# A change to a kernel

A Trainium2 kernel in raw Bass. Each change is traced through the code before it is run; then its result is given, and at the end why.

## The inputs

The reference program's inputs, by name, type and shape:

~~~text
x: float32 [128, 64, 256]
adj: float32 [64, 64]
L0_gnn_Wg0: float32 [256, 256]
L0_gnn_bg0: float32 [256]
L0_gnn_Wg1: float32 [256, 256]
L0_gnn_bg1: float32 [256]
L0_gnn_Wih: float32 [4, 1024, 256]
L0_gnn_Whh: float32 [4, 1024, 256]
L0_gnn_bih: float32 [4, 1024]
L0_gnn_bhh: float32 [4, 1024]
L1_gnn_W1: float32 [256, 512]
L1_gnn_W2: float32 [512, 1024]
L1_gnn_W3: float32 [1024, 256]
L2_gnn_W1: float32 [256, 128]
L2_gnn_b1: float32 [128]
L2_gnn_W2: float32 [128, 256]
L2_gnn_b2: float32 [256]
L3_gnn_W_lin: float32 [256, 256]
L3_gnn_W_val: float32 [256, 256]
L3_gnn_a: float32 [4, 64]
L3_gnn_W_out: float32 [256, 256]
L3_gnn_src: int32 [512]
L3_gnn_dst: int32 [512]
~~~

## The kernel

This version passes the check below. Parts that the changes do not touch are left out, as marked.

~~~python
from contextlib import ExitStack
import concourse.bass as bass
from concourse import mybir
ALU = mybir.AluOpType
ACT = mybir.ActivationFunctionType
F32 = mybir.dt.float32
BF16 = mybir.dt.bfloat16
I32 = mybir.dt.int32
AX_X = mybir.AxisListType.X
BATCH, T, D = 128, 64, 256
P = 128
GB = 16
NGRP = BATCH // GB
GT = GB * T
TILES = GT // P
HALF = TILES // 2
HN = HALF * P
EDGES = 512
HEADS = 4
# ... lines 20 to 24 left out
def prepare(nc, dram, keep):
    N = T
    with ExitStack() as ctx:
        def sb(name, shape, dt=F32):
            return ctx.enter_context(nc.sbuf_tensor(name, shape, dt))
        def sem(name):
            return ctx.enter_context(nc.semaphore(name))
        ps = ctx.enter_context(nc.psum_tensor("ps_prep", [P, 8, 512], F32))
# ... lines 33 to 38 left out
        ident = keep["ident"]
        ones = sb("ones", [N, P])
# ... lines 41 to 84 left out
        made = sem("consts_made")
# ... lines 86 to 101 left out
        def _(sp):
            for half in range(2):
                rows = slice(half * N, half * N + N)
# ... lines 105 to 145 left out
        def _(dve):
            done = [0]
            def link(ins):
                done[0] += 1
                ins.then_inc(link_s, 1)
                dve.wait_ge(link_s, done[0])
# ... lines 152 to 193 left out
            link(v.tensor_tensor(w["bias"][:, :], w["bias"][:, :], w["bih"][:, :], ALU.add))
# ... lines 195 to 198 left out
            STEP = 24
            with dve.Fori(0, steps_k) as k:
                base = dve.snap(k * STEP)
# ... lines 202 to 274 left out
            PER = CHAIN + 8
            with dve.Fori(0, PASSES) as it:
                base = dve.snap(it * PER)
# ... lines 278 to 413 left out
            bdu, bdut = keep["bd_U"], keep["bd_UT"]
            link(v.memset(bdu[:, :], 0.0))
            link(v.memset(bdut[:, :], 0.0))
            for half in range(2):
                r = slice(half * N, half * N + N)
                link(v.tensor_copy(bdu[r, r], ps[r, 6, 0:N]))
                link(v.tensor_copy(bdut[r, r], ps[r, 6, N:2 * N]))
def col(ap):
# ... lines 422 to 441 stand in the diff
    for p in range(2, MAX_SKIP + 1):
        units += [(p, 0, step, fc) for step in range(p) for fc in range(2)]
    return units
UNITS = lstm_units()
FIRST_UNIT = {p: min(u for u, x in enumerate(UNITS) if x[0] == p) for p in range(1, MAX_SKIP + 1)}
def gates_of(step):
    return (0, 2, 3) if step == 0 else (0, 2, 1, 3)
def f_count(u):
    return sum(1 for x in UNITS[:u] if x[2] > 0)
def windows(buf, kc, p, tile, step):
    if p == 1:
        return buf[:, kc, tile * 512:(tile + 1) * 512]
# ... lines 454 to 460 left out
def layers_0_1(nc, dram, keep):
    with ExitStack() as ctx:
        def sb(name, shape, dt=F32):
            return ctx.enter_context(nc.sbuf_tensor(name, shape, dt))
        def sem(name):
            return ctx.enter_context(nc.semaphore(name))
        w = keep["w"]
        ps = ctx.enter_context(nc.psum_tensor("ps_a", [P, 8, 512], F32))
        X = sb("a_x", [P, TILES, D])
        XR = sb("a_xr", [P, TILES, D])
        AXT = sb("a_axt", [P, 2, GT])
        Y = sb("a_y", [P, TILES, D])
        arena = sb("a_arena", [P, 16384])
        H1T = arena[:, 0:2048].rearrange("p (c n) -> p c n", c=2)
        HT = arena[:, 2048:4096].rearrange("p (c n) -> p c n", c=2)
        HB = arena[:, 4096:6144].rearrange("p (c n) -> p c n", c=2)
# ... lines 477 to 483 left out
        stats = sb("a_stats", [P, HALF, 6])
        mv = sb("a_mv", [P, HALF, 2])
        var = sb("a_var", [P, HALF])
        rstd = sb("a_rstd", [P, HALF])
        mhalf = sb("a_mhalf", [P, HALF])
        ident, bda, bdw = keep["ident"], keep["bd_adjT"], keep["bd_wT"]
        x_in = sem("x_loaded")
# ... lines 491 to 501 left out
        x1_sb = sem("x1_sb")
# ... lines 503 to 507 left out
        x2_ps, x2_sb = sem("x2_ps"), sem("x2_sb")
        var_ready, rstd_ready = sem("var_ready"), sem("rstd_ready")
        stored = sem("x2_stored")
        dve_passed = sem("a_dve_passed")
        own = sem("dve_own")
# ... lines 513 to 515 left out
        LN_CALLS = 4
        block = ctx.enter_context(nc.Block())
        @block.sync
        def _(sp):
            src = dram["x"].rearrange("(g t p) d -> g p t d", p=P, t=TILES)
            dst = dram["x2"].rearrange("(g t p) d -> g p t d", p=P, t=TILES)
# ... lines 522 to 538 left out
        def _(pe):
            mm = nc.tensor.matmul
# ... lines 541 to 547 left out
            with pe.Fori(0, NGRP) as i:
# ... lines 549 to 573 left out
                for u, (p, tile, step, fc) in enumerate(UNITS):
# ... lines 575 to 578 left out
                    src = HT if p == 1 else HB
# ... lines 580 to 646 left out
        def _(act):
            a = nc.scalar.activation
            keep["weights_wait"](act)
            with act.Fori(0, NGRP) as i:
# ... lines 651 to 677 left out
                for h in range(2):
                    act.wait_ge(s1_ps, i * 2 + (h + 1))
                    a(S1[:, 4 * h:4 * h + 4, :], ps[:, 4 * h:4 * h + 4, :], ACT.Relu).then_inc(s1_sb, 1)
                for h in range(2):
                    act.wait_ge(ws_ps, i * 2 + (h + 1))
                    a(WS[:, h, 0:2, :], ps[:, 4 * h:4 * h + 2, :], ACT.Copy).then_inc(ws_act, 1)
                for h in range(2):
                    for oc in range(0, 8, 2):
                        act.wait_ge(s2_ps, i * 16 + (8 * h + oc + 1))
                        a(S2[:, h, oc, :], ps[:, 4 * h + oc % 4, :], ACT.Relu).then_inc(s2_act, 1)
                for h in range(2):
                    act.wait_ge(y3_ps, i * 2 + (h + 1))
                    a(Y[:, 4 * h:4 * h + 4, :], ps[:, 4 * h:4 * h + 2, :], ACT.Copy).then_inc(y3_sb, 1)
        @block.vector
        def _(dve):
            v = nc.vector
            keep["weights_wait"](dve)
            per = keep["dve_links_a"]
            v.memset(var[:, :], 0.0).then_inc(x2_sb, 2)
# ... lines 697 to 703 stand in the diff
                    dve.wait_ge(own, turn + n_own[0])
                for h in range(2):
                    dve.wait_ge(y_ps, i * 2 + (h + 1))
                    v.tensor_tensor(Y[:, 4 * h:4 * h + 4, :],
                                    ps[:, 4 * h:4 * h + 2, :].rearrange("p b (t n) -> p (b t) n", n=D),
                                    across(w["bg1"], HALF), ALU.add).then_inc(y_sb, 1)
                for u, (p, tile, step, fc) in enumerate(UNITS):
# ... lines 711 to 714 left out
                    if step == 0:
# ... lines 716 to 722 left out
                    if last_step:
                        out = windows(HB, fc, p, tile, step)
                        if step > 0 and fc == 0:
                            dve.wait_ge(xpart, i * NF + (f_count(u) + 2))
                    else:
                        out = cells(HS[:, step % 2, fc, :], p)
                    dve.wait_ge(tc_sb, i * NU + (u + 1))
                    v.tensor_tensor(out, cells(g[3], p), cells(g[2], p), ALU.mult).then_inc(h_sb, 1)
                for h in range(2):
                    dve.wait_ge(ht_ps, i * 2 + (h + 1))
                    if h == 0:
                        keep["wait_stored"](dve, stored, i)
                    ins = v.tensor_tensor(XR[:, 4 * h:4 * h + 4, :], X[:, 4 * h:4 * h + 4, :],
# ... lines 736 to 743 stand in the diff
                for h in range(2):
                    for oc in range(1, 8, 2):
                        dve.wait_ge(s2_ps, i * 16 + (8 * h + oc + 1))
                        v.tensor_scalar(S2[:, h, oc, :], ps[:, 4 * h + oc % 4, :], 0.0, None, ALU.max)\
                            .then_inc(s2_dve, 1)
                for h in range(2):
                    dve.wait_ge(x2_ps, i * 2 + (h + 1))
# ... lines 751 to 758 stand in the diff
def layers_2_3(nc, dram, keep):
# ... lines 760 to 765 stand in the diff
        def sem(name):
            return ctx.enter_context(nc.semaphore(name))
        ps = ctx.enter_context(nc.psum_tensor("ps_b", [P, 8, 512], F32))
        ident, bdu, bdut = keep["ident"], keep["bd_U"], keep["bd_UT"]
        W1 = sb("b_W1", [P, 2, 128])
        b1 = sb("b_b1", [P, 1])
        W2 = sb("b_W2", [P, D])
# ... lines 773 to 779 stand in the diff
        src_f = sb("b_src_f", [P, EDGES])
        dst_f = sb("b_dst_f", [P, EDGES])
        ecol_i = sb("b_ecol_i", [P, 2, CH], I32)
        ecol = sb("b_ecol", [P, 2, CH])
        node_i = sb("b_node_i", [P, 1], I32)
        node = sb("b_node", [P, 1])
        col_i = sb("b_col_i", [P, P], I32)
        colm = sb("b_colm", [P, P])
        SRC = sb("b_src1h", [P, EDGES])
        DST = sb("b_dst1h", [P, EDGES])
# ... lines 790 to 813 stand in the diff
        PRO = sb("b_pro", [P, 2, CH, 8, N])
        PT = sb("b_pt", [P, 2, HEADS, N])
        YT = sb("b_yt", [P, 2, GT])
        stats = sb("b_stats", [P, HALF, 6])
        mv = sb("b_mv", [P, HALF, 2])
        var = sb("b_var", [P, HALF])
        rstd = sb("b_rstd", [P, HALF])
        mhalf = sb("b_mhalf", [P, HALF])
        w_in = sem("b_weights")
        const = sem("b_const")
        prep = sem("b_prep")
        aa_in, aa_ps, z_in, z_ps, loga_sb = sem("aa_in"), sem("aa_ps"), sem("z_in"), sem("z_ps"), sem("loga_sb")
        x_in = sem("b_x_loaded")
        ux_ps, ux_sb = sem("ux_ps"), sem("ux_sb")
        hid_ps, hid_sb = sem("hid_ps"), sem("hid_sb")
        o2_ps, o2_sb = sem("o2_ps"), sem("o2_sb")
        x3_ps, x3_sb = sem("x3_ps"), sem("x3_sb")
# ... lines 831 to 837 stand in the diff
                                                       sem("rg_ps"), sem("at_sb"))
        pro_sb, pt_ps, pt_sb, yt_ps, yt_sb = sem("pro_sb"), sem("pt_ps"), sem("pt_sb"), sem("yt_ps"), sem("yt_sb")
        fin_ps, fin_sb = sem("fin_ps"), sem("fin_sb")
        var_ready, rstd_ready = sem("b_var_ready"), sem("b_rstd_ready")
        stored = sem("out_stored")
        dve_passed, pe_passed = sem("b_dve_passed"), sem("b_pe_passed")
        own = sem("b_dve_own")
        LN_CALLS = 4
        block = ctx.enter_context(nc.Block())
        @block.sync
# ... lines 848 to 854 stand in the diff
                    .then_inc(w_in, 16)
            for q, name in enumerate(("src", "dst")):
                sp.dma_start(ecol_i[:, q, :], dram[name + "_col"]).then_inc(w_in, 16)
            sp.dma_start(adjT[:, :], dram["adjT"]).then_inc(w_in, 16)
            sp.dma_start(W1[:, :, :], dram["L2_W1"].rearrange("(c p) n -> p c n", p=P)).then_inc(w_in, 16)
            sp.dma_start(b1[:, :], dram["L2_b1"].rearrange("(p o) -> p o", o=1)).then_inc(w_in, 16)
            sp.dma_start(W2[:, :], dram["L2_W2"]).then_inc(w_in, 16)
            sp.dma_start(b2[:, :], dram["L2_b2"].rearrange("(o d) -> o d", o=1).to_broadcast([P, D])).then_inc(w_in, 16)
            for q, name in enumerate(("W_linT", "W_valT")):
                sp.dma_start(Wlv[:, :, q * D:(q + 1) * D], dram[name].rearrange("(c p) n -> p c n", p=P))\
                    .then_inc(w_in, 16)
            sp.dma_start(Wout[:, :, :], dram["W_outT"].rearrange("(c p) n -> p c n", p=P)).then_inc(w_in, 16)
# ... lines 867 to 882 stand in the diff
            g.memset(mhalf[:, :], -0.5).then_inc(const, 1)
            g.memset(ones[:, :], 1.0).then_inc(const, 1)
            g.memset(eps[:, :], 1e-8).then_inc(const, 1)
            g.memset(APAD[:, :, :], 0.0).then_inc(const, 1)
            g.iota(node_i[:, :], pattern=[[0, 1]], base=0, channel_multiplier=1).then_inc(const, 1)
            g.iota(col_i[:, :], pattern=[[0, 2], [1, N]], base=0, channel_multiplier=0).then_inc(const, 1)
            pool.wait_ge(const, 6)
            with pool.Fori(0, NGRP * LN_CALLS) as n:
                pool.wait_ge(var_ready, n + 1)
                g.tensor_tensor(rstd[:, :], var[:, :], mhalf[:, :], ALU.pow).then_inc(rstd_ready, 1)
        @block.tensor
        def _(pe):
            mm = nc.tensor.matmul
# ... lines 896 to 1068 stand in the diff
            done = [0]
            def made(ins):
                done[0] += 1
                ins.then_inc(prep, 1)
                dve.wait_ge(prep, done[0])
            dve.wait_ge(const, 6)
# ... lines 1075 to 1081 stand in the diff
            made(v.tensor_copy(ecol[:, :, :], ecol_i[:, :, :]))
# ... lines 1083 to 1149 stand in the diff
                            SRCT[:, c, :].rearrange("p (o n) -> p o n", o=1).to_broadcast([P, 8, N]),
# ... lines 1151 to 1164 stand in the diff
    dram = dict(x=x, adj=adj, adjT=adjT, L2_W1=L2_W1, L2_b1=L2_b1, L2_W2=L2_W2, L2_b2=L2_b2, W_linT=W_linT,
                W_valT=W_valT, W_outT=W_outT, a=a, src=src, dst=dst, src_col=src_col,
                dst_col=dst_col, out=out)
    dram["x2"] = nc.dram_tensor("x2_scratch", (BATCH * T, D), F32).ap()
    with ExitStack() as ctx:
        keep = {n: ctx.enter_context(nc.sbuf_tensor(n, [P, P], F32))
                for n in ("ident", "bd_adjT", "bd_wT", "bd_U", "bd_UT")}
        weights_in = ctx.enter_context(nc.semaphore("weights_in"))
        stored_credit = 0
        def wait_stored(eng, stored, i):
            eng.wait_ge(stored, i * 16 + 16)
        keep["wait_stored"] = wait_stored
        with ExitStack() as ctx_w:
            def sb(name, shape):
                return ctx_w.enter_context(nc.sbuf_tensor(name, shape, F32))
# ... lines 1180 to 1186 left out
            loads = [(w["bg0"][:, :], bg0.rearrange("(o d) -> o d", o=1)),
# ... lines 1188 to 1191 left out
                     (w["W1"][:, :, :], L1_W1.rearrange(by_rows, p=P)),
# ... lines 1193 to 1196 left out
            def load_weights(sp):
                for d, s in loads:
                    sp.dma_start(d, s).then_inc(weights_in, 16)
            keep["load_weights"] = load_weights
            keep["weights_wait"] = lambda eng: eng.wait_ge(weights_in, 16 * len(loads))
            keep["dve_links_a"] = LINKS_A
            prepare(nc, dram, keep)
            layers_0_1(nc, dram, keep)
# ... lines 1205 to 1211 stand in the diff
    import concourse.bacc as _bacc
    from concourse import mybir as _mybir
    from concourse.bass_utils import run_bass_kernel_spmd as _run
    i = {k: _np.asarray(v) for k, v in inputs.items()}
    def by_chunk(b):
        return b.reshape(MAX_SKIP, 8, P).transpose(2, 0, 1).reshape(P, MAX_SKIP * 8)
    laid = dict(
        x=i["x"].reshape(BATCH * T, D), adj=i["adj"], adjT=i["adj"].T, Wg0=i["L0_gnn_Wg0"], bg0=i["L0_gnn_bg0"],
# ... lines 1220 to 1224 left out
        dst=i["L3_gnn_dst"], src_col=i["L3_gnn_src"].reshape(-1, P).T, dst_col=i["L3_gnn_dst"].reshape(-1, P).T)
# ... lines 1226 to 1235 left out
~~~

## The check

Each version is built for the chip and then run in the instruction-level simulator with its race detector on. The run must end, and the outputs must be finite and agree with the reference within bounds. A version can fail by a data race, a semaphore race, a deadlock, NaN or inf, wrong values, a read of memory that it has not written, or a refusal by the build. The simulator fills memory that was never written with NaN and refuses most reads of bytes that still belong to an earlier tile. The race detector takes semaphore waits and drains, with what follows from them, as order. Queue order serves between TensorE's matmuls and transposes, except in the row-tile case below; on another engine it does not order a compute instruction's write after an earlier compute instruction's read, whatever the distance. It also counts as data races, when nothing orders them, two engines on one PSUM bank and 32-partition quadrant, reads included; two matmuls from different row tiles of one tiling mode into one bank and quadrant; and two Pool instructions in which different Q7 cores both read or both write the same 16 partitions, the cores being counted from each operand's start partition. A wait on an engine's compute instruction covers its earlier compute instructions. Most reads of SBUF or PSUM bytes last written under another tensor's name are refused, padding included.

## Change 1, to the kernel above

~~~diff
--- before.py
+++ after.py
@@ -422,20 +422,24 @@
     return ap.rearrange("p (n o) -> p n o", o=1)
 def settle(eng, passed):
     eng.sem_inc(passed, 1)
-def layer_norm(nc, eng, link, ln, half, src, dst, turn, stats, mv, var, rstd, var_ready, rstd_ready, passed):
+def at(turn, per, n):
+    j, k = turn
+    return add(j * (2 * per), k * per + n)
+def add(base, n):
+    return base + n
+def layer_norm(nc, eng, link, ln_value, rows, stats, mv, var, rstd, var_ready, rstd_ready, passed):
     v = nc.vector
     for t in range(HALF):
-        ins = v.bn_stats(stats[:, t, :], src[:, t, :])
+        ins = v.bn_stats(stats[:, t, :], rows[:, t, :])
     link(ins)
     settle(eng, passed)
     for t in range(HALF):
         ins = v.bn_aggr(mv[:, t, :], stats[:, t, :])
     link(ins)
     v.tensor_scalar(var[:, :], mv[:, :, 1], LN_EPS, None, ALU.add).then_inc(var_ready, 1)
-    eng.wait_ge(rstd_ready, turn * ln[1] + (ln[0] + 1))
-    ln[0] += 1
+    eng.wait_ge(rstd_ready, ln_value[0] + 1)
     for t in range(HALF):
-        ins = v.tensor_scalar(dst[:, t, :], src[:, t, :], mv[:, t, 0:1], rstd[:, t:t + 1], ALU.subtract, ALU.mult)
+        ins = v.tensor_scalar(rows[:, t, :], rows[:, t, :], mv[:, t, 0:1], rstd[:, t:t + 1], ALU.subtract, ALU.mult)
     return ins
 def lstm_units():
     units = [(1, tile, 0, fc) for tile in range(2) for fc in range(2)]
@@ -697,7 +701,6 @@
             with dve.Fori(0, NGRP) as i:
                 turn = dve.snap(i * per)
                 n_own = [0]
-                ln = [0, LN_CALLS]
                 def link(ins):
                     n_own[0] += 1
                     ins.then_inc(own, 1)
@@ -736,8 +739,8 @@
                                           ps[:, 4 * h:4 * h + 2, :].rearrange("p b (t n) -> p (b t) n", n=D),
                                           ALU.add)
                     link(ins)
-                    layer_norm(nc, dve, link, ln, h, XR[:, 4 * h:4 * h + 4, :], XR[:, 4 * h:4 * h + 4, :], i, stats,
-                               mv, var, rstd, var_ready, rstd_ready, dve_passed).then_inc(x1_sb, 1)
+                    layer_norm(nc, dve, link, [i * LN_CALLS + (0 + h)], XR[:, 4 * h:4 * h + 4, :], stats, mv, var,
+                               rstd, var_ready, rstd_ready, dve_passed).then_inc(x1_sb, 1)
                 for h in range(2):
                     dve.wait_ge(ws_ps, i * 2 + (h + 1))
                     v.tensor_copy(WS[:, h, 2:4, :], ps[:, 4 * h + 2:4 * h + 4, :]).then_inc(ws_dve, 1)
@@ -751,8 +754,8 @@
                     link(v.tensor_tensor(XR[:, 4 * h:4 * h + 4, :], XR[:, 4 * h:4 * h + 4, :],
                                          ps[:, 4 * h + 2:4 * h + 4, :].rearrange("p b (t n) -> p (b t) n", n=D),
                                          ALU.add))
-                    layer_norm(nc, dve, link, ln, h, XR[:, 4 * h:4 * h + 4, :], XR[:, 4 * h:4 * h + 4, :], i, stats,
-                               mv, var, rstd, var_ready, rstd_ready, dve_passed).then_inc(x2_sb, 1)
+                    layer_norm(nc, dve, link, [i * LN_CALLS + (2 + h)], XR[:, 4 * h:4 * h + 4, :], stats, mv, var,
+                               rstd, var_ready, rstd_ready, dve_passed).then_inc(x2_sb, 1)
                 assert n_own[0] == per, n_own[0]
 def across(row, n):
     return row[:, :].rearrange("p (o d) -> p o d", o=1).to_broadcast([P, n, D])
@@ -760,6 +763,7 @@
     N = T
     CH = EDGES // P
     ROWS = GB * HEADS
+    NH = N // 2
     with ExitStack() as ctx:
         def sb(name, shape, dt=F32):
             return ctx.enter_context(nc.sbuf_tensor(name, shape, dt))
@@ -773,7 +777,7 @@
         b2 = sb("b_b2", [P, D])
         Wlv = sb("b_Wlv", [P, 2, 2 * D])
         Wout = sb("b_Wout", [P, 2, D])
-        APAD = sb("b_apad", [P, 2, 2 * ROWS - HEADS])
+        APAD = sb("b_apad", [P, 2, ROWS - HEADS + P])
         adjT = sb("b_adjT", [N, N])
         src_i = sb("b_src_i", [P, EDGES], I32)
         dst_i = sb("b_dst_i", [P, EDGES], I32)
@@ -790,24 +794,26 @@
         GS = sb("b_gs", [P, EDGES])
         SRCT = sb("b_srcT", [P, CH, N])
         DSTT = sb("b_dstT", [P, CH, P])
-        NEG = sb("b_neg", [ROWS, N, EDGES], BF16)
-        LOGA = sb("b_loga", [ROWS, EDGES])
-        ones = sb("b_ones", [N, ROWS])
-        eps = sb("b_eps", [ROWS, 1])
+        SRClo = SRC[0:NH, :]
+        SRChi = sb("b_src1h_hi", [NH, EDGES])
+        NEG = sb("b_neg", [P, NH, EDGES], BF16)
+        LOGA = sb("b_loga", [P, EDGES])
+        ones = sb("b_ones", [N, P])
+        eps = sb("b_eps", [P, 1])
         X = sb("b_x", [P, TILES, D])
-        XR = sb("b_xr", [P, TILES, D])
+        XR2 = sb("b_xr", [P, 2, TILES, D])
         FT = sb("b_ft", [P, 2, GT])
         HT = sb("b_ht", [P, GT])
         Y = sb("b_y", [P, TILES, D])
-        QV = sb("b_qv", [P, TILES, 2 * D])
+        QV2 = sb("b_qv", [P, 2, TILES, 2 * D])
         ABS = sb("b_abs", [P, 2, EDGES])
         LR = sb("b_lrelu", [P, 2, 2, EDGES])
-        ES = sb("b_es", [ROWS, EDGES])
+        ES = sb("b_es", [P, EDGES])
         EX = sb("b_ex", [ROWS, EDGES])
         JUNK = 8
-        mjunk = sb("b_mjunk", [ROWS, JUNK, EDGES], BF16)
-        m = sb("b_m", [ROWS, N])
-        mT = sb("b_mT", [N, ROWS])
+        mjunk = sb("b_mjunk", [P, JUNK, EDGES], BF16)
+        m = sb("b_m", [P, NH])
+        mT = sb("b_mT", [NH, P])
         EXT = sb("b_ext", [P, CH, ROWS])
         RD = sb("b_rd", [N, ROWS])
         AT = sb("b_at", [P, CH, ROWS])
@@ -831,7 +837,7 @@
         xt_ps, xt_sb = sem("xt_ps"), sem("xt_sb")
         qv_ps, qv_sb = sem("qv_ps"), sem("qv_sb")
         pair_ps, abs_sb, lr_sb = sem("pair_ps"), sem("abs_sb"), sem("lr_sb")
-        score_ps = sem("score_ps")
+        score_ps, es_sb = sem("score_ps"), sem("es_sb")
         m_sb, mT_ps, mT_sb, mg_ps, d_sb, ex_sb = (sem("m_sb"), sem("mT_ps"), sem("mT_sb"), sem("mg_ps"), sem("d_sb"),
                                                   sem("ex_sb"))
         ext_ps, ext_sb, den_ps, rd_sb, rg_ps, at_sb = (sem("ext_ps"), sem("ext_sb"), sem("den_ps"), sem("rd_sb"),
@@ -848,7 +854,7 @@
         def _(sp):
             src = dram["x2"].rearrange("(g t p) d -> g p t d", p=P, t=TILES)
             dst = dram["out"].rearrange("(g t p) d -> g p t d", p=P, t=TILES)
-            sp.sem_inc(stored, 16)
+            sp.sem_inc(stored, 32)
             two = [(src_i, "src"), (dst_i, "dst")]
             for tile, name in two:
                 sp.dma_start(tile[:, :], dram[name].rearrange("(o e) -> o e", o=1).to_broadcast([P, EDGES]))\
@@ -867,16 +873,20 @@
             sp.wait_ge(const, 6)
             for head in range(HEADS):
                 c, s = head // 2, head % 2
-                sp.dma_start(APAD[s * N:(s + 1) * N, c, ROWS - HEADS + head:ROWS - HEADS + head + 1],
-                             dram["a"][head, :].rearrange("(f o) -> f o", o=1)).then_inc(w_in, 16)
+                for at in (ROWS - HEADS + head, 2 * ROWS - HEADS + head):
+                    sp.dma_start(APAD[s * N:(s + 1) * N, c, at:at + 1],
+                                 dram["a"][head, :].rearrange("(f o) -> f o", o=1)).then_inc(w_in, 16)
             sp.dma_start(X[:, :, :], src[0]).then_inc(x_in, 16)
             for g in range(NGRP):
                 if g + 1 < NGRP:
                     sp.wait_ge(x3_sb, 2 * (g + 1))
                     sp.dma_start(X[:, :, :], src[g + 1]).then_inc(x_in, 16)
-                sp.wait_ge(fin_sb, 2 * (g + 2))
-                sp.dma_start(dst[g], XR[:, :, :]).then_inc(stored, 16)
-            sp.wait_ge(stored, 16 * (NGRP + 1))
+                if g >= 1:
+                    sp.wait_ge(fin_sb, 2 * (g + 1))
+                    sp.dma_start(dst[g - 1], XR2[:, (g - 1) % 2, :, :]).then_inc(stored, 16)
+            sp.wait_ge(fin_sb, 2 * (NGRP + 1))
+            sp.dma_start(dst[NGRP - 1], XR2[:, (NGRP - 1) % 2, :, :]).then_inc(stored, 16)
+            sp.wait_ge(stored, 16 * (NGRP + 2))
         @block.gpsimd
         def _(pool):
             g = nc.gpsimd
@@ -896,173 +906,214 @@
             pe.wait_ge(aa_in, 1)
             mm(ps[0:N, 0, :], adjT[:, :], DST[0:N, :], start=True, stop=True).then_inc(aa_ps, 1)
             pe.wait_ge(z_in, 1)
-            mm(ps[0:ROWS, 1, :], ones[:, :], ES[0:N, :], start=True, stop=True).then_inc(z_ps, 1)
+            mm(ps[:, 1, :], ones[:, :], ES[0:N, :], start=True, stop=True).then_inc(z_ps, 1)
             pe.wait_ge(loga_sb, 1)
-            with pe.Fori(0, NGRP) as i:
-                pe.wait_ge(x_in, i * 16 + 16)
-                for h in range(2):
-                    if h == 1:
-                        pe.wait_ge(fin_sb, i * 2 + 2)
+            def spectral(turn, h, step):
+                if step == 0:
+                    pe.wait_ge(x_in, at(turn, 16, 16))
+                    if h == 0:
+                        pe.wait_ge(fin_sb, at(turn, 2, 0))
+                    else:
+                        pe.wait_ge(x3_sb, at(turn, 2, 1))
                     for c in range(2):
                         for t in range(HALF):
-                            last = mm(ps[:, 4 * h + c, t * P:(t + 1) * P], X[:, 4 * h + t, c * P:(c + 1) * P],
+                            last = mm(ps[:, 5 + c, t * P:(t + 1) * P], X[:, 4 * h + t, c * P:(c + 1) * P],
                                       bdu[:, :], start=True, stop=True)
                     last.then_inc(ux_ps, 1)
-                for h in range(2):
-                    pe.wait_ge(ux_sb, i * 2 + (h + 1))
+                elif step == 1:
+                    pe.wait_ge(ux_sb, at(turn, 2, h + 1))
                     for kc in range(2):
-                        last = mm(ps[:, 4 * h + 2, :], W1[:, kc, :], FT[:, kc, h * HN:(h + 1) * HN],
+                        last = mm(ps[:, 7, :], W1[:, kc, :], FT[:, kc, h * HN:(h + 1) * HN],
                                   start=(kc == 0), stop=(kc == 1))
                     last.then_inc(hid_ps, 1)
-                for h in range(2):
-                    pe.wait_ge(hid_sb, i * 2 + (h + 1))
+                elif step == 2:
+                    pe.wait_ge(hid_sb, at(turn, 2, h + 1))
                     for t in range(HALF):
-                        last = mm(ps[:, 4 * h + t // 2, (t % 2) * D:(t % 2 + 1) * D],
+                        last = mm(ps[:, 5 + t // 2, (t % 2) * D:(t % 2 + 1) * D],
                                   HT[:, (4 * h + t) * P:(4 * h + t + 1) * P], W2[:, :], start=True, stop=True)
                     last.then_inc(o2_ps, 1)
-                for h in range(2):
-                    pe.wait_ge(o2_sb, i * 2 + (h + 1))
+                else:
+                    pe.wait_ge(o2_sb, at(turn, 2, h + 1))
                     for u in range(2):
-                        last = mm(ps[:, 4 * h + 2 + u, :], bdut[:, :], Y[:, 4 * h + 2 * u:4 * h + 2 * u + 2, :],
+                        last = mm(ps[:, 5 + u, :], bdut[:, :], Y[:, 4 * h + 2 * u:4 * h + 2 * u + 2, :],
                                   start=True, stop=True)
                     last.then_inc(x3_ps, 1)
-                for h in range(2):
-                    pe.wait_ge(x3_sb, i * 2 + (h + 1))
+            def queries(turn, par):
+                for h in range(2):
+                    pe.wait_ge(x3_sb, at(turn, 2, h + 1))
                     for c in range(2):
                         for t in range(HALF):
-                            last = nc.tensor.transpose(ps[:, 4 * h + c, t * P:(t + 1) * P],
-                                                       XR[:, 4 * h + t, c * P:(c + 1) * P], ident[:, :])
+                            last = nc.tensor.transpose(ps[:, 2 * h + c, t * P:(t + 1) * P],
+                                                       XR2[:, par, 4 * h + t, c * P:(c + 1) * P], ident[:, :])
                     last.then_inc(xt_ps, 1)
-                for h in range(2):
-                    pe.wait_ge(xt_sb, i * 2 + (h + 1))
+                pe.wait_ge(es_sb, at(turn, 1, 1))
+                for h in range(2):
+                    pe.wait_ge(xt_sb, at(turn, 2, 1 if h == 0 else 2))
                     for t in range(HALF):
                         for kc in range(2):
-                            last = mm(ps[:, 4 * h + t, :], FT[:, kc, (4 * h + t) * P:(4 * h + t + 1) * P],
+                            last = mm(ps[:, 4 * (1 - h) + t, :], FT[:, kc, (4 * h + t) * P:(4 * h + t + 1) * P],
                                       Wlv[:, kc, :], start=(kc == 0), stop=(kc == 1))
                     last.then_inc(qv_ps, 1)
-                pe.wait_ge(qv_sb, i * 2 + 2)
-                def pairs(b):
-                    r = slice((b % 2) * N, (b % 2 + 1) * N)
-                    if b >= 2:
-                        pe.wait_ge(lr_sb, i * GB + (b - 1))
-                    for c in range(2):
-                        last = mm(ps[:, 2 * (b % 2) + c, :], QV[r, b // 2, c * P:(c + 1) * P], GS[r, :],
-                                  start=True, stop=True)
-                    last.then_inc(pair_ps, 1)
-                def scores(b):
-                    pe.wait_ge(lr_sb, i * GB + (b + 1))
-                    for c in range(2):
-                        at = ROWS - HEADS - HEADS * b
-                        last = mm(ps[0:ROWS, 4, :], APAD[:, c, at:at + ROWS], LR[:, b % 2, c, :],
-                                  start=(b == 0 and c == 0), stop=(b == GB - 1 and c == 1))
-                    last.then_inc(score_ps, 1)
-                pairs(0)
-                for b in range(1, GB):
-                    pairs(b)
-                    scores(b - 1)
-                scores(GB - 1)
-                pe.wait_ge(m_sb, i + 1)
-                settle(pe, pe_passed)
-                nc.tensor.transpose(ps[0:N, 5, 0:ROWS], m[:, :], ident[0:ROWS, 0:ROWS]).then_inc(mT_ps, 1)
-                pe.wait_ge(mT_sb, i + 1)
-                settle(pe, pe_passed)
-                mm(ps[0:ROWS, 6, :], mT[:, :], SRC[0:N, :], start=True, stop=True).then_inc(mg_ps, 1)
-                pe.wait_ge(ex_sb, i + 1)
+            def pairs(turn, par, b):
+                r = slice((b % 2) * N, (b % 2 + 1) * N)
+                if b >= 2:
+                    pe.wait_ge(lr_sb, at(turn, GB, b - 1))
+                for c in range(2):
+                    last = mm(ps[:, 2 * (b % 2) + c, :], QV2[r, par, b // 2, c * P:(c + 1) * P], GS[r, :],
+                              start=True, stop=True)
+                last.then_inc(pair_ps, 1)
+            def scores(turn, b):
+                pe.wait_ge(lr_sb, at(turn, GB, b + 1))
+                if b == 0:
+                    pe.wait_ge(fin_sb, at(turn, 2, 2))
+                for c in range(2):
+                    col0 = ROWS - HEADS - HEADS * b
+                    last = mm(ps[:, 4, :], APAD[:, c, col0:col0 + P], LR[:, b % 2, c, :],
+                              start=(b == 0 and c == 0), stop=(b == GB - 1 and c == 1))
+                last.then_inc(score_ps, 1)
+            def softmax(turn):
+                pe.wait_ge(m_sb, at(turn, 1, 1))
+                nc.tensor.transpose(ps[0:NH, 5, 0:P], m[:, :], ident[:, :]).then_inc(mT_ps, 1)
+                pe.wait_ge(mT_sb, at(turn, 1, 1))
+                mm(ps[0:ROWS, 6, :], mT[:, 0:ROWS], SRClo, start=True, stop=False)
+                mm(ps[0:ROWS, 6, :], mT[:, ROWS:P], SRChi[:, :], start=False, stop=True).then_inc(mg_ps, 1)
+                pe.wait_ge(ex_sb, at(turn, 1, 1))
                 settle(pe, pe_passed)
                 for c in range(CH):
                     last = nc.tensor.transpose(ps[:, 7, c * ROWS:(c + 1) * ROWS], EX[:, c * P:(c + 1) * P],
                                                ident[0:ROWS, 0:ROWS])
                 last.then_inc(ext_ps, 1)
-                pe.wait_ge(ext_sb, i + 1)
+                pe.wait_ge(ext_sb, at(turn, 1, 1))
                 for c in range(CH):
                     last = mm(ps[0:N, 5, 0:ROWS], SRCT[:, c, :], EXT[:, c, :], start=(c == 0), stop=(c == CH - 1))
                 last.then_inc(den_ps, 1)
-                pe.wait_ge(rd_sb, i + 1)
+                pe.wait_ge(rd_sb, at(turn, 1, 1))
                 for c in range(CH):
                     last = mm(ps[:, 6, c * ROWS:(c + 1) * ROWS], SRC[0:N, c * P:(c + 1) * P], RD[:, :], start=True,
                               stop=True)
                 last.then_inc(rg_ps, 1)
-                def node_matrices(t):
-                    pe.wait_ge(pro_sb, i * TILES + (t + 1))
-                    if t >= 2:
-                        pe.wait_ge(pt_sb, i * TILES + (t - 1))
-                    for c in range(CH):
-                        last = mm(ps[:, t % 2, :], DSTT[:, c, :], PRO[:, t % 2, c, :, :], start=(c == 0),
-                                  stop=(c == CH - 1))
-                    last.then_inc(pt_ps, 1)
-                def values(t):
-                    pe.wait_ge(pt_sb, i * TILES + (t + 1))
-                    if t >= 2:
-                        pe.wait_ge(yt_sb, i * TILES + (t - 1))
-                    for b in range(2):
-                        r = slice(b * N, (b + 1) * N)
-                        for c in range(2):
-                            last = mm(ps[:, 2 + 2 * (t % 2) + b, c * P:(c + 1) * P],
-                                      QV[r, t, D + c * P:D + (c + 1) * P], PT[r, t % 2, 2 * c:2 * c + 2, :],
-                                      start=True, stop=True)
-                    last.then_inc(yt_ps, 1)
-                node_matrices(0)
-                for t in range(1, TILES):
-                    node_matrices(t)
-                    values(t - 1)
-                values(TILES - 1)
-                for h in range(2):
-                    pe.wait_ge(yt_sb, i * TILES + (4 * h + 4))
-                    if h == 0:
-                        pe.wait_ge(pt_sb, i * TILES + TILES)
+            def node_matrices(turn, t):
+                pe.wait_ge(pro_sb, at(turn, TILES, t + 1))
+                if t >= 2:
+                    pe.wait_ge(pt_sb, at(turn, TILES, t - 1))
+                for c in range(CH):
+                    last = mm(ps[:, t % 2, :], DSTT[:, c, :], PRO[:, t % 2, c, :, :], start=(c == 0),
+                              stop=(c == CH - 1))
+                last.then_inc(pt_ps, 1)
+            def values(turn, par, t):
+                pe.wait_ge(pt_sb, at(turn, TILES, t + 1))
+                if t >= 2:
+                    pe.wait_ge(yt_sb, at(turn, TILES, t - 1))
+                for b in range(2):
+                    r = slice(b * N, (b + 1) * N)
+                    for c in range(2):
+                        last = mm(ps[:, 2 + 2 * (t % 2) + b, c * P:(c + 1) * P],
+                                  QV2[r, par, t, D + c * P:D + (c + 1) * P], PT[r, t % 2, 2 * c:2 * c + 2, :],
+                                  start=True, stop=True)
+                last.then_inc(yt_ps, 1)
+            def one_turn(turn, nxt, par):
+                pairs(turn, par, 0)
+                for b in range(1, GB + 1):
+                    if b < GB:
+                        pairs(turn, par, b)
+                    scores(turn, b - 1)
+                    if nxt and b % 2 == 0:
+                        spectral(nxt, (b // 2 - 1) // 4, (b // 2 - 1) % 4)
+                if nxt:
+                    queries(nxt, 1 - par)
+                    pe.wait_ge(qv_sb, at(nxt, 2, 2))
+                softmax(turn)
+                node_matrices(turn, 0)
+                for t in range(1, TILES + 1):
+                    if t < TILES:
+                        node_matrices(turn, t)
+                    values(turn, par, t - 1)
+                pe.wait_ge(yt_sb, at(turn, TILES, TILES))
+                for h in range(2):
                     for t in range(HALF):
                         for kc in range(2):
-                            last = mm(ps[:, 6 - 2 * h + t // 2, (t % 2) * D:(t % 2 + 1) * D],
+                            last = mm(ps[:, 4 + 2 * h + t // 2, (t % 2) * D:(t % 2 + 1) * D],
                                       YT[:, kc, (4 * h + t) * P:(4 * h + t + 1) * P], Wout[:, kc, :],
                                       start=(kc == 0), stop=(kc == 1))
                     last.then_inc(fin_ps, 1)
+            for h in range(2):
+                for step in range(4):
+                    spectral((0, 0), h, step)
+            queries((0, 0), 0)
+            pe.wait_ge(qv_sb, 2)
+            with pe.Fori(0, NGRP // 2 - 1) as j:
+                one_turn((j, 0), (j, 1), 0)
+                one_turn((j, 1), (j, 2), 1)
+            j = NGRP // 2 - 1
+            one_turn((j, 0), (j, 1), 0)
+            one_turn((j, 1), None, 1)
         @block.scalar
         def _(act):
             a = nc.scalar.activation
             act.wait_ge(z_ps, 1)
             act.wait_ge(w_in, B_DMAS * 16)
             act.wait_ge(const, 6)
-            a(LOGA[:, :], ps[0:ROWS, 1, :], ACT.Ln, bias=eps[:, 0:1]).then_inc(loga_sb, 1)
-            with act.Fori(0, NGRP) as i:
-                for h in range(2):
-                    act.wait_ge(ux_ps, i * 2 + (h + 1))
-                    a(FT[:, :, h * HN:(h + 1) * HN], ps[:, 4 * h:4 * h + 2, :], ACT.Copy).then_inc(ux_sb, 1)
-                for h in range(2):
-                    act.wait_ge(hid_ps, i * 2 + (h + 1))
-                    a(HT[:, h * HN:(h + 1) * HN], ps[:, 4 * h + 2, :], ACT.Relu, bias=b1[:, 0:1]).then_inc(hid_sb, 1)
-                for h in range(2):
-                    act.wait_ge(xt_ps, i * 2 + (h + 1))
-                    a(FT[:, :, h * HN:(h + 1) * HN], ps[:, 4 * h:4 * h + 2, :], ACT.Copy).then_inc(xt_sb, 1)
-                for h in range(2):
-                    act.wait_ge(qv_ps, i * 2 + (h + 1))
-                    a(QV[:, 4 * h:4 * h + 4, :], ps[:, 4 * h:4 * h + 4, :], ACT.Copy).then_inc(qv_sb, 1)
+            a(LOGA[:, :], ps[:, 1, :], ACT.Ln, bias=eps[:, 0:1]).then_inc(loga_sb, 1)
+            def spectral(turn, h, step):
+                if step == 0:
+                    act.wait_ge(ux_ps, at(turn, 2, h + 1))
+                    a(FT[:, :, h * HN:(h + 1) * HN], ps[:, 5:7, :], ACT.Copy).then_inc(ux_sb, 1)
+                elif step == 1:
+                    act.wait_ge(hid_ps, at(turn, 2, h + 1))
+                    a(HT[:, h * HN:(h + 1) * HN], ps[:, 7, :], ACT.Relu, bias=b1[:, 0:1]).then_inc(hid_sb, 1)
+            def queries(turn, par):
+                for h in range(2):
+                    act.wait_ge(xt_ps, at(turn, 2, h + 1))
+                    a(FT[:, :, h * HN:(h + 1) * HN], ps[:, 2 * h:2 * h + 2, :], ACT.Copy).then_inc(xt_sb, 1)
+                for h in range(2):
+                    act.wait_ge(qv_ps, at(turn, 2, h + 1))
+                    b = 4 * (1 - h)
+                    a(QV2[:, par, 4 * h:4 * h + 4, :], ps[:, b:b + 4, :], ACT.Copy).then_inc(qv_sb, 1)
+            def one_turn(turn, nxt, par):
                 for b in range(GB):
-                    act.wait_ge(pair_ps, i * GB + (b + 1))
+                    act.wait_ge(pair_ps, at(turn, GB, b + 1))
                     if b >= 1:
-                        act.wait_ge(lr_sb, i * GB + b)
+                        act.wait_ge(lr_sb, at(turn, GB, b))
                     a(ABS[:, :, :], ps[:, 2 * (b % 2):2 * (b % 2) + 2, :], ACT.Abs, scale=0.4).then_inc(abs_sb, 1)
-                act.wait_ge(mT_ps, i + 1)
-                a(mT[:, :], ps[0:N, 5, 0:ROWS], ACT.Copy).then_inc(mT_sb, 1)
-                act.wait_ge(d_sb, i + 1)
-                a(EX[:, :], ES[:, :], ACT.Exp).then_inc(ex_sb, 1)
-                act.wait_ge(ext_ps, i + 1)
+                    if nxt and b % 2 == 0 and b > 0:
+                        spectral(nxt, (b // 2 - 1) // 4, (b // 2 - 1) % 4)
+                if nxt:
+                    queries(nxt, 1 - par)
+                act.wait_ge(mT_ps, at(turn, 1, 1))
+                a(mT[:, :], ps[0:NH, 5, 0:P], ACT.Copy).then_inc(mT_sb, 1)
+                act.wait_ge(d_sb, at(turn, 1, 1))
+                a(EX[:, :], ES[0:ROWS, :], ACT.Exp).then_inc(ex_sb, 1)
+                act.wait_ge(ext_ps, at(turn, 1, 1))
                 a(EXT[:, :, :], ps[:, 7, 0:CH * ROWS].rearrange("p (c r) -> p c r", c=CH), ACT.Copy)\
                     .then_inc(ext_sb, 1)
-                for t in range(TILES):
-                    act.wait_ge(pt_ps, i * TILES + (t + 1))
-                    for b in range(2):
-                        r = slice(b * N, (b + 1) * N)
-                        last = a(PT[r, t % 2, :, :],
-                                 ps[r, t % 2, b * HEADS * N:(b + 1) * HEADS * N].rearrange("p (h n) -> p h n", n=N),
-                                 ACT.Copy)
-                    last.then_inc(pt_sb, 1)
-                    act.wait_ge(yt_ps, i * TILES + (t + 1))
-                    o = ps[:, 2 + 2 * (t % 2):4 + 2 * (t % 2), 0:D].rearrange("p b (c s n) -> p b c s n", c=2, s=2)
-                    y = YT[:, :, t * P:(t + 1) * P].rearrange("p c (b n) -> p b c n", b=2)
-                    for s in range(2):
-                        r = slice(s * N, (s + 1) * N)
-                        last = a(y[r, :, :, :], o[r, :, :, s, :], ACT.Copy)
-                    last.then_inc(yt_sb, 1)
+                for t in range(TILES + 1):
+                    if t < TILES:
+                        act.wait_ge(pt_ps, at(turn, TILES, t + 1))
+                        for b in range(2):
+                            r = slice(b * N, (b + 1) * N)
+                            last = a(PT[r, t % 2, :, :],
+                                     ps[r, t % 2, b * HEADS * N:(b + 1) * HEADS * N]
+                                     .rearrange("p (h n) -> p h n", n=N), ACT.Copy)
+                        last.then_inc(pt_sb, 1)
+                    if t > 0:
+                        q = t - 1
+                        act.wait_ge(yt_ps, at(turn, TILES, q + 1))
+                        o = ps[:, 2 + 2 * (q % 2):4 + 2 * (q % 2), 0:D].rearrange("p b (c s n) -> p b c s n", c=2, s=2)
+                        y = YT[:, :, q * P:(q + 1) * P].rearrange("p c (b n) -> p b c n", b=2)
+                        for s in range(2):
+                            r = slice(s * N, (s + 1) * N)
+                            last = a(y[r, :, :, :], o[r, :, :, s, :], ACT.Copy)
+                        last.then_inc(yt_sb, 1)
+            for h in range(2):
+                for step in range(2):
+                    spectral((0, 0), h, step)
+            queries((0, 0), 0)
+            with act.Fori(0, NGRP // 2 - 1) as j:
+                one_turn((j, 0), (j, 1), 0)
+                one_turn((j, 1), (j, 2), 1)
+            j = NGRP // 2 - 1
+            one_turn((j, 0), (j, 1), 0)
+            one_turn((j, 1), None, 1)
         @block.vector
         def _(dve):
             v = nc.vector
@@ -1075,7 +1126,9 @@
             dve.wait_ge(w_in, B_DMAS * 16)
             made(v.tensor_copy(node[:, :], node_i[:, :]))
             made(v.tensor_scalar(EXT[:, 0, 0:1], node[:, :], float(N), -float(N), ALU.is_ge, ALU.mult))
+            made(v.tensor_scalar(EXT[:, 0, 1:2], EXT[:, 0, 0:1], 0.5, None, ALU.mult))
             made(v.tensor_tensor(node[:, :], node[:, :], EXT[:, 0, 0:1], ALU.add))
+            made(v.tensor_scalar(RD[0:NH, 0:1], node[0:NH, :], float(NH), None, ALU.add))
             made(v.tensor_copy(colm[:, :], col_i[:, :]))
             made(v.tensor_copy(src_f[:, :], src_i[:, :]))
             made(v.tensor_copy(dst_f[:, :], dst_i[:, :]))
@@ -1083,67 +1136,76 @@
             made(v.tensor_scalar(SRC[:, :], src_f[:, :], node[:, 0:1], None, ALU.is_equal))
             v.tensor_scalar(DST[:, :], dst_f[:, :], node[:, 0:1], None, ALU.is_equal).then_inc(aa_in, 1)
             dve.wait_ge(aa_in, 1)
+            made(v.tensor_scalar(SRChi[:, :], src_f[0:NH, :], RD[0:NH, 0:1], None, ALU.is_equal))
             made(v.tensor_tensor(GS[:, :], SRC[:, :], DST[:, :], ALU.add))
             for c in range(CH):
                 made(v.tensor_scalar(SRCT[:, c, :], colm[:, 0:N], ecol[:, 0, c:c + 1], None, ALU.is_equal))
                 made(v.tensor_scalar(DSTT[:, c, :], colm[:, :], ecol[:, 1, c:c + 1], None, ALU.is_equal))
             dve.wait_ge(aa_ps, 1)
             v.tensor_tensor(ES[0:N, :], ps[0:N, 0, :], SRC[0:N, :], ALU.mult).then_inc(z_in, 1)
-            for n in range(N):
-                made(v.tensor_scalar(NEG[:, n, :], src_f[0:ROWS, :], float(n), -1e30, ALU.not_equal, ALU.mult))
+            made(v.tensor_scalar(src_f[:, :], src_f[:, :], EXT[:, 0, 1:2], None, ALU.add))
+            for n in range(NH):
+                made(v.tensor_scalar(NEG[:, n, :], src_f[:, :], float(n), -1e30, ALU.not_equal, ALU.mult))
+            v.memset(var[:, :], 0.0).then_inc(fin_sb, 2)
             dve.wait_ge(loga_sb, 1)
-            per = keep["dve_links_b"]
-            v.memset(var[:, :], 0.0).then_inc(fin_sb, 2)
-            with dve.Fori(0, NGRP) as i:
-                turn = dve.snap(i * per)
-                n_own = [0]
-                ln = [0, LN_CALLS]
-                def link(ins):
-                    n_own[0] += 1
-                    ins.then_inc(own, 1)
-                    dve.wait_ge(own, turn + n_own[0])
-                for h in range(2):
-                    dve.wait_ge(o2_ps, i * 2 + (h + 1))
+            v.memset(m[:, :], 0.0).then_inc(es_sb, 1)
+            def link(ins):
+                n_own[0] += 1
+                ins.then_inc(own, 1)
+                dve.wait_ge(own, add(link_base[0], n_own[0]))
+            def finish_rows(turn, h, ln_at, dst, banks, x, done_sem):
+                rows = dst[:, 4 * h:4 * h + 4, :]
+                link(v.tensor_tensor(rows, x[:, 4 * h:4 * h + 4, :],
+                                     ps[:, banks:banks + 2, :].rearrange("p b (t n) -> p (b t) n", n=D), ALU.add))
+                ln_value[0] = ln_at
+                layer_norm(nc, dve, link, ln_value, rows, stats, mv, var, rstd, var_ready, rstd_ready, dve_passed)\
+                    .then_inc(done_sem, 1)
+            def spectral(turn, par, h, step):
+                if step == 2:
+                    dve.wait_ge(o2_ps, at(turn, 2, h + 1))
                     v.tensor_tensor(Y[:, 4 * h:4 * h + 4, :],
-                                    ps[:, 4 * h:4 * h + 2, :].rearrange("p b (t n) -> p (b t) n", n=D),
-                                    across(b2, HALF), ALU.add).then_inc(o2_sb, 1)
-                for h in range(2):
-                    dve.wait_ge(x3_ps, i * 2 + (h + 1))
+                                    ps[:, 5:7, :].rearrange("p b (t n) -> p (b t) n", n=D), across(b2, HALF),
+                                    ALU.add).then_inc(o2_sb, 1)
+                elif step == 3:
+                    dve.wait_ge(x3_ps, at(turn, 2, h + 1))
                     if h == 0:
-                        keep["wait_stored"](dve, stored, i)
-                    link(v.tensor_tensor(XR[:, 4 * h:4 * h + 4, :], X[:, 4 * h:4 * h + 4, :],
-                                         ps[:, 4 * h + 2:4 * h + 4, :].rearrange("p b (t n) -> p (b t) n", n=D),
-                                         ALU.add))
-                    layer_norm(nc, dve, link, ln, h, XR[:, 4 * h:4 * h + 4, :], XR[:, 4 * h:4 * h + 4, :], i, stats,
-                               mv, var, rstd, var_ready, rstd_ready, dve_passed).then_inc(x3_sb, 1)
+                        dve.wait_ge(stored, at(turn, 16, 16))
+                    finish_rows(turn, h, at(turn, LN_CALLS, h - 1), XR2[:, par, :, :], 5, X, x3_sb)
+            def one_turn(turn, nxt, par):
+                XR = XR2[:, par, :, :]
                 for b in range(GB):
-                    dve.wait_ge(abs_sb, i * GB + (b + 1))
+                    dve.wait_ge(abs_sb, at(turn, GB, b + 1))
                     if b >= 2:
-                        dve.wait_ge(score_ps, i * GB + (b - 1))
+                        dve.wait_ge(score_ps, at(turn, GB, b - 1))
                     v.scalar_tensor_tensor(LR[:, b % 2, :, :], ps[:, 2 * (b % 2):2 * (b % 2) + 2, :], 0.6,
                                            ABS[:, :, :], ALU.mult, ALU.add).then_inc(lr_sb, 1)
-                dve.wait_ge(score_ps, i * GB + GB)
-                link(v.tensor_tensor(ES[:, :], ps[0:ROWS, 4, :], LOGA[:, :], ALU.add))
+                    if nxt and b % 2 == 0 and b > 0:
+                        spectral(nxt, 1 - par, (b // 2 - 1) // 4, (b // 2 - 1) % 4)
+                if nxt:
+                    spectral(nxt, 1 - par, 1, 3)
+                dve.wait_ge(score_ps, at(turn, GB, GB))
+                v.tensor_tensor(ES[:, :], ps[:, 4, :], LOGA[:, :], ALU.add).then_inc(es_sb, 1)
+                dve.wait_ge(es_sb, at(turn, 1, 2))
                 settle(dve, dve_passed)
-                for n in range(N):
+                for n in range(NH):
                     last = v.tensor_tensor_reduce(mjunk[:, n % JUNK, :], ES[:, :], NEG[:, n, :], 1.0, -3e38, ALU.add,
                                                   ALU.max, m[:, n:n + 1])
-                    if n % JUNK == JUNK - 1 and n < N - 1:
+                    if n % JUNK == JUNK - 1 and n < NH - 1:
                         link(last)
                         settle(dve, dve_passed)
                 last.then_inc(m_sb, 1)
-                dve.wait_ge(mg_ps, i + 1)
-                v.tensor_tensor(ES[:, :], ES[:, :], ps[0:ROWS, 6, :], ALU.subtract).then_inc(d_sb, 1)
-                dve.wait_ge(den_ps, i + 1)
+                dve.wait_ge(mg_ps, at(turn, 1, 1))
+                v.tensor_tensor(ES[0:ROWS, :], ES[0:ROWS, :], ps[0:ROWS, 6, :], ALU.subtract).then_inc(d_sb, 1)
+                dve.wait_ge(den_ps, at(turn, 1, 1))
                 link(v.tensor_scalar(RD[:, :], ps[0:N, 5, 0:ROWS], TINY, None, ALU.max))
                 v.reciprocal(RD[:, :], RD[:, :]).then_inc(rd_sb, 1)
-                dve.wait_ge(rg_ps, i + 1)
+                dve.wait_ge(rg_ps, at(turn, 1, 1))
                 v.tensor_tensor(AT[:, :, :], EXT[:, :, :],
                                 ps[:, 6, 0:CH * ROWS].rearrange("p (c r) -> p c r", c=CH), ALU.mult).then_inc(at_sb, 1)
-                dve.wait_ge(at_sb, i + 1)
+                dve.wait_ge(at_sb, at(turn, 1, 1))
                 for t in range(TILES):
                     if t >= 2:
-                        dve.wait_ge(pt_ps, i * TILES + (t - 1))
+                        dve.wait_ge(pt_ps, at(turn, TILES, t - 1))
                     for c in range(CH):
                         last = v.tensor_tensor(
                             PRO[:, t % 2, c, :, :],
@@ -1151,14 +1213,23 @@
                             col(AT[:, c, 8 * t:8 * t + 8]).to_broadcast([P, 8, N]), ALU.mult)
                     last.then_inc(pro_sb, 1)
                 for h in range(2):
-                    dve.wait_ge(fin_ps, i * 2 + (h + 1))
-                    link(v.tensor_tensor(XR[:, 4 * h:4 * h + 4, :], XR[:, 4 * h:4 * h + 4, :],
-                                         ps[:, 6 - 2 * h:8 - 2 * h, :].rearrange("p b (t n) -> p (b t) n", n=D),
-                                         ALU.add))
-                    layer_norm(nc, dve, link, ln, h, XR[:, 4 * h:4 * h + 4, :], XR[:, 4 * h:4 * h + 4, :], i, stats,
-                               mv, var, rstd, var_ready, rstd_ready, dve_passed).then_inc(fin_sb, 1)
-                assert n_own[0] == per, n_own[0]
-B_DMAS = 16
+                    dve.wait_ge(fin_ps, at(turn, 2, h + 1))
+                    finish_rows(turn, h, at(turn, LN_CALLS, (4 if nxt else 2) + h), XR, 4 + 2 * h, XR, fin_sb)
+            n_own, link_base, ln_value = [0], [0], [0]
+            for h in range(2):
+                spectral((0, 0), 0, h, 2)
+                spectral((0, 0), 0, h, 3)
+            first, per = n_own[0], keep["dve_links_b"]
+            with dve.Fori(0, NGRP // 2 - 1) as j:
+                n_own[0], link_base[0] = first, dve.snap(j * (2 * per))
+                one_turn((j, 0), (j, 1), 0)
+                one_turn((j, 1), (j, 2), 1)
+                assert n_own[0] == first + 2 * per, n_own[0] - first
+            j = NGRP // 2 - 1
+            link_base[0] = (j - 1) * 2 * per
+            one_turn((j, 0), (j, 1), 0)
+            one_turn((j, 1), None, 1)
+B_DMAS = 20
 def build(nc, x, adj, adjT, Wg0, bg0, Wg1, bg1, WihT, WhhT, bih, bhh, L1_W1, L1_W2, L1_W3, L2_W1, L2_b1, L2_W2, L2_b2,
           W_linT, W_valT, W_outT, a, src, dst, src_col,
           dst_col, out):
@@ -1205,7 +1276,7 @@
         keep["dve_links_b"] = LINKS_B
         layers_2_3(nc, dram, keep)
 LINKS_A = 24
-LINKS_B = 21
+LINKS_B = 16
 _OUT = (BATCH, T, D)
 def kernel(**inputs):
     import numpy as _np
~~~

### Trace

Step 1, the hunks in order.
- `layer_norm` takes `ln_value` and one `rows`; its wait becomes `rstd_ready >= ln_value[0] + 1`, and the counter `ln[0] += 1` is gone. New `at` and `add`.
- Layers 0 and 1: two call sites pass `[i * LN_CALLS + (0 + h)]` and `(2 + h)`.
- Layers 2 and 3, buffers: `APAD` grows to 188 columns; `NEG`, `LOGA`, `ES`, `m` and `mjunk` span 128 partitions with `NH` = 32; `SRChi` is new; `XR2` and `QV2` are doubled.
- New semaphore `es_sb`; SP starts `stored` at 32 and stores one group late.
- PE, ACT and DVE: the next turn's spectral work runs inside this turn's pair loop, on banks 5 to 7; two turns per loop trip.
- `B_DMAS` 20, `LINKS_B` 16.

Step 2, layers 0 and 1. Per group the four calls wait for 4i+1, 4i+2, 4i+3 and 4i+4. The old formula gave the same values from `turn * ln[1] + (ln[0] + 1)`. Unchanged in effect.

Step 3, constants. `col0 = 60 - 4b`, and the columns 60+head and 124+head land on output rows 4b+head and 64+4b+head. At b=15 the window is 0 to 128, inside 188. Four heads with two DMAs each are 8 instead of 4, so 16 becomes 20. `src_f` is shifted by -32 on partitions 64 to 127 only after `SRC` and `SRChi` have read it, each through `made`. `RD[0:NH, 0:1]` is written before `SRChi` reads it. The two halves of `m` are recombined by two K=32 matmuls into bank 6, `start=True` and then `start=False`. This arithmetic holds.

Step 4, stores. DVE waits for `at(turn, 16, 16)`, which is 16T+16. T=0 and T=1 pass on the initial 32. T=2 needs 48, so store 0 must have landed. Store 1 needs `fin_sb >= 6`, which DVE gives only after passing that wait, so the two stores' increments cannot mix at this wait. The last wait is 160 = 32 + 8·16. Closed.

Step 5, banks. Can spectral work overwrite banks 5 to 7 while the last turn's output is being read? `pe.wait_ge(fin_sb, at(turn, 2, 0))` is 2T, which means turn T-2 is finished. The half h=1 waits for `x3_sb` 2T+1. Scores in bank 4 wait for `fin_sb` 2·turn+2. The first `qv` half takes banks 4 to 7 after `es_sb` T+1 and `x3_sb` 2T+2. The second takes banks 0 to 3 after `xt_sb` 2. These waits cover the readers.

Step 6, engine order in the pair loop. PE issues spectral item b//2-1 after `scores(b-1)`. ACT meets items 0, 1, 4 and 5 at b=2, 4, 10 and 12. DVE meets items 2, 3 and 6 at b=6, 8 and 14, and item 7 after the loop. At b=8 PE needs `LR` 7, which DVE gives after item 2, already issued at PE's b=6. No cycle arises from this order.

Step 7, link counts. The prologue makes two calls of `finish_rows` with 3 links each, so `first` = 6. One turn has 6 (next rows) + 3 (reduce groups at n=7, 15, 23) + 1 (`RD`) + 6 (finish) = 16, matching `LINKS_B`. After three trips the total is 6+96 = 102; the tail has base 64 and `n_own` 38, again 102.

Step 8, `rstd_ready`. Pool performs one `pow` per `var_ready`, so call number c of `layer_norm` must wait for c. In DVE's order: prologue calls 1 and 2; turn 0 has calls 3 and 4 (rows of T=1) and 5 and 6 (finish); turn 1 has 7 and 8, then 9 and 10.
The finish calls pass `at(turn, LN_CALLS, (4 if nxt else 2) + h)`. Turn 0 gives 4+h, and plus 1 that is 5 and 6, correct. Turn 7 gives 28+2+h+1 = 31 and 32, also correct.
The spectral calls pass `at(turn, LN_CALLS, h - 1)`. With turn (0, 0) and h=0 this is -1, and `eng.wait_ge(rstd_ready, ln_value[0] + 1)` waits for 0. Call 1 needs 1. For h=1 the wait is 1, but call 2 needs 2.

Step 9, what the first call does. DVE writes `var` and raises `var_ready`; the wait for 0 passes at once. The four `tensor_scalar` instructions then read `rstd[:, t:t + 1]`. Pool, released by `var_ready` 1, writes `rstd`. Does another wait order the two? The links before it cover only `bn_stats` and `bn_aggr`; `x3_sb` is raised after the read; Pool waits only for `var_ready`, raised before the read. Nothing joins them in either direction. The Trainium skill says that engines run independently and meet only through semaphores. This is a data race on `rstd` on every schedule. If the read comes before the write, it also meets bytes that this phase never wrote.

Step 10, the next group's rows. T=1, h=0: `at((0, 1), 4, -1)` = 3, so the wait is 4. Only three `var_ready` increments exist then, because call 4 comes after this wait in DVE's program. Pool stops at 3, so DVE would stand for ever in turn 0. That is a certain deadlock too, but later than the prologue's race. In the loop `j` changes nothing: 8j+3+1 against a needed 8j+3.

Step 11, remaining places. `mjunk` reuses 8 slots behind `link`. `PT[t % 2]` is rewritten after `pt_ps` t+1, which PE raises after `values(t-2)`. The two removed `settle(pe, ...)` lines raised a semaphore that no printed line waits on; the data waits `m_sb` and `mT_sb` remain.

Step 12, weighing. The off-by-one in the spectral calls has two certain results: the unordered read of `rstd` by DVE against Pool's `pow` in the prologue, and the hang in turn 0. The first is met earlier. It might be reported as an unwritten read or as NaN instead, but the underlying fault is the unordered pair. The forecast is a data race on `rstd`, with the deadlock behind it.

Verdict before the run: it fails with a data race (chance of passing: 3 in 100).

### Result

The version read memory that it had not written, or went out of bounds.

~~~text
RuntimeError: Attempt to read data for sbuf tensor b_rstd (id: 133) accessed memory that's uninitialized
~~~

## Trying a fix

Steps 8 and 9 found it: the spectral argument `h - 1` makes call 1 wait for 0, so DVE read `b_rstd` before Pool's `pow` wrote it, the message's uninitialized read. Repair needs counts h+1 in the prologue and 4T-1+h for T≥1.

~~~diff
--- before.py
+++ after.py
@@ -1171,5 +1171,5 @@
                     if h == 0:
                         dve.wait_ge(stored, at(turn, 16, 16))
-                    finish_rows(turn, h, at(turn, LN_CALLS, h - 1), XR2[:, par, :, :], 5, X, x3_sb)
+                    finish_rows(turn, h, at(turn, LN_CALLS, h - 2 if turn[1] else h), XR2[:, par, :, :], 5, X, x3_sb)
             def one_turn(turn, nxt, par):
                 XR = XR2[:, par, :, :]
~~~

Only the prologue passes `turn[1]` as 0, so its waits become 1 and 2. Turns `(j, 1)` wait for 8j+3+h, turns `(j, 2)` for 8j+7+h, which also removes step 10's deadlock. The finish calls already fit, ending at 32, Pool's total. No link or buffer changes. The loop, which this version never reached, could still hide a race or a bound on values, but steps 3 to 7 show none in banks, stores or link counts. Chance of passing: 90 in 100.

The patched version passed the check.

The run confirms the new waits through all 32 calls of `layer_norm` in layers 2 and 3: the read no longer fails and no deadlock follows. It tests the change as a whole, so no other hunk is proven alone, and the patched version was not run on a chip. The patch cures the fault: each call waits for its own `pow` and no later one. The overlapped turns stay, and nothing is given up. No other printed call needs mending.

## Why change 1 failed

The rule: call number c of `layer_norm` must wait for c, since Pool raises `rstd_ready` once per `var_ready`. Before the change, `turn * ln[1] + (ln[0] + 1)` kept it, with `ln[0]` counting the calls in program order.

A chip would be harmed (not run): the Trainium skill's architecture overview says engines synchronize only through semaphores, so stale or unset values could be used. The later wait for 4 with three increments would also hang.

The trace in hindsight. Steps 8 and 9 found the cause, and their numbers hold on recount. Two details were loose without changing their step's conclusion: step 9 leaves out the link on the row add in `finish_rows`, and step 5's `xt_sb` 2 is 2T+2 in the code. Step 12 went wrong. It ranked "the unordered read of `rstd` by DVE against Pool's `pow`" as a race and set the unwritten read aside as something that "might be reported". It assumed, without checking, that the unordered pair would be reported before the read itself.

The printed code pointed the other way. `rstd = sb("b_rstd", [P, HALF])` shows no initial write, the first call's wait is for 0, and Pool's `tensor_tensor` begins only after `var_ready` from the instruction just in front of the read. The check names a read of unwritten memory as its own failure. Step 9 had even noted such bytes, as an "if".

Step 10's second fault is right by count. The hang itself was not seen, as the read stopped the simulation first. The patched version waits for 3 there and runs to the end.

To carry over. When a running wait count becomes a formula and calls are reordered, number the calls in program order and compare each wait, the prologue's first. If a first wait falls to 0 or less and the buffer has no earlier write, the read may meet unwritten memory, and that may be reported before the race.
